# A change to a kernel

A Trainium2 kernel in raw Bass. Each change is traced through the code before it is run; then its result is given, and at the end why.

## The inputs

From the reference program:

~~~python
kernel_name = 'mk_adj_resnorm_d4_adj_r2_0f46ea'
~~~

The reference program's inputs, by name, type and shape:

~~~text
x: float32 [32, 256, 128]
adj: float32 [256, 256]
L0_gnn_bias_in: float32 [256, 128]
L0_gnn_bias_out: float32 [256, 128]
L0_gnn_gate_w_in: float32 [128, 1]
L0_gnn_gate_b_in: float32 [256, 1]
L0_gnn_gate_w_out: float32 [128, 1]
L0_gnn_gate_b_out: float32 [256, 1]
L0_gnn_loop_gate: float32 [128, 1]
L1_gnn_W1: float32 [256, 128]
L1_gnn_b1: float32 [256]
L1_gnn_g1: float32 [256]
L1_gnn_be1: float32 [256]
L1_gnn_W2: float32 [128, 256]
L1_gnn_b2: float32 [128]
L1_gnn_g2: float32 [128]
L1_gnn_be2: float32 [128]
L2_gnn_W: float32 [128, 128]
L2_gnn_a: float32 [256, 1]
L3_gnn_Wg0: float32 [128, 128]
L3_gnn_bg0: float32 [128]
L3_gnn_Wg1: float32 [128, 128]
L3_gnn_bg1: float32 [128]
L3_gnn_Wih: float32 [4, 512, 128]
L3_gnn_Whh: float32 [4, 512, 128]
L3_gnn_bih: float32 [4, 512]
L3_gnn_bhh: float32 [4, 512]
~~~

## The kernel

This version passes the check below. Parts that the changes do not touch are left out, as marked.

~~~python
from contextlib import ExitStack
import concourse.bass as bass
import numpy as np
from concourse import mybir
from concourse.alu_op_type import AluOpType as ALU
F32 = mybir.dt.float32
ACT = mybir.ActivationFunctionType
AX = mybir.AxisListType
P = 128
BATCH, NODES, FEAT = 32, 256, 128
NC = NODES // P
GB = 4
GROUPS = BATCH // GB
TILES = NC * GB
COLS = GB * NODES
HID = 256
HC = HID // P
BANK = 512
SKIPS = 4
EPS = 1e-5
SLOPE = 0.2
MASKED = -1e30
STEPS = [(1, 0, 0, NODES // 2), (1, 0, NODES // 2, NODES // 2)]
for _p in range(2, SKIPS + 1):
    STEPS += [(_p, _s, 0, NODES // _p) for _s in range(_p)]
NSTEP = len(STEPS)
# ... lines 27 to 36 left out
EARLY = {}
# ... lines 38 to 42 left out
LATER = {}
# ... lines 44 to 49 left out
def build(nc, x, xt, adj, early_in, later_in, lstm_w, out):
    ctx = ExitStack()
    with ctx:
        def sb(name, shape):
            return ctx.enter_context(nc.sbuf_tensor(name, [P] + shape, F32))
        def sem(name):
            return ctx.enter_context(nc.semaphore(name))
        def reach(eng, s, n):
            if isinstance(n, int) and n <= 0:
                return
            eng.wait_ge(s, n)
        X1 = sb("X1", [GROUPS, TILES * P])
        HB = sb("HB", [HC, GROUPS * COLS])
        O2T = HB[:, 0, :]
        late = HB[:, 1, :].rearrange("p (k n) -> p k n", k=4)
        MS, E1, E2 = (late[:, k, :].rearrange("p (t n) -> p t n", n=NODES) for k in range(3))
        PT = MS
        HS = late[:, 3, 0:2 * BANK].rearrange("p (k n) -> p k n", k=2)
        ZF = late[:, 3, 2 * BANK:4 * BANK]
# ... lines 69 to 75 stand in the diff
        X2T = one_a
# ... lines 77 to 83 stand in the diff
        X2 = sb("X2", [TILES * P])
        Y = sb("Y", [TILES * P])
        V2 = Y
        WH = sb("WH", [TILES, P + 2])
        HT = sb("HT", [2, COLS])
        raw = sb("raw", [8, BANK])
        raw_f = raw[:]
        XT = raw[:, 0:4, :].rearrange("p (k r) n -> p k (r n)", k=2)
        TG = [raw_f[:, q, :] for q in range(4)]
        TC, CA, CF, CELL = (raw_f[:, 4 + q, :] for q in range(4))
        WT = sb("WT", [2, SKIPS * 4, P])
        ident = sb("ident", [P])
        AD = sb("AD", [2, NC, NODES])
        ADJ, ADJT = AD[:, 0], AD[:, 1]
        AHT = sb("AHT", [NC, NODES])
        SUMS = sb("SUMS", [NODES])
        ones = sb("ones", [P])
        NEG = sb("NEG", [NC, NODES])
        early = sb("early", [NEARLY])
        later = sb("later", [NLATER])
        def first(name):
            at, n = EARLY[name]
            return early[:, at:at + n]
        def rest(name):
            at, n = LATER[name]
            return later[:, at:at + n]
        GW = first("GW")
# ... lines 111 to 121 left out
        GZ = sb("GZ", [TILES, 4])
        GT = sb("GT", [TILES, 4])
        GG = sb("GG", [TILES, 4])
        GS = sb("GS", [TILES])
        ST1 = sb("ST1", [HC, GROUPS * 2, 6])
# ... lines 127 to 148 stand in the diff
        x_in = [x_in0, x_in1]
        sent = [sent0, sent1]
        KEPT = 16 * GROUPS // 2
        setup_pe, setup_dve, setup_step, deg_ok, dinv_ok = (
            sem(n) for n in ("setup_pe", "setup_dve", "setup_step", "deg_ok", "dinv_ok"))
        gate_ps, gate_z, gate_t, gate_g, gate_s = (
            sem(n) for n in ("gate_ps", "gate_z", "gate_t", "gate_g", "gate_s"))
        agg0_ps, loop_ok, bias_a, bias_b, bias_ok, mix1, mix2, mix3 = (
            sem(n) for n in ("agg0_ps", "loop_ok", "bias_a", "bias_b", "bias_ok", "mix1", "mix2", "mix3"))
        ln = [{s: sem(f"ln{k}_{s}") for s in ("stats", "sum", "dif", "sqd", "mean", "m2", "var", "rstd", "out")} for k in range(4)]
        agg1_ps, agg1_ok, hid_ps, hid_ok, hid_st = (
# ... lines 160 to 178 stand in the diff
        ORDER = [(c, b) for c in range(NC) for b in range(GB)]
        def col(name, k=0, n=1):
            at = LATER[name][0] + k
            return later[:, at:at + n]
        def steps_view(buf, k):
            nw = STEPS[k][3]
            return buf[:, 0:nw * GB].rearrange("p (w b) -> p w b", b=GB)
        def ht_view(par, k):
            p, s, t0, nw = STEPS[k]
            span = HT[:, par, t0 * GB:(t0 + nw * p) * GB]
            return span.rearrange("p (w q b) -> p w q b", q=p, b=GB)[:, :, s, :]
        def by_batch(buf):
            return buf.rearrange("p (n b) -> p b n", b=GB)
# ... lines 192 to 197 stand in the diff
            def load(g, par):
                reach(sp, mix3, g - 1)
                sp.dma_start(XIN[:, par], x[g]).then_inc(x_in[par], 16)
                sp.dma_start(XT[:, par], xt[g]).then_inc(x_in[par], 16)
            def keep(g, par):
                sp.wait_ge(ln[0]["out"], TILES * (g + 1))
                sp.dma_start(X1[:, g, :], X1S[:, par]).then_inc(sent[par], 16)
# ... lines 205 to 210 left out
            with sp.Fori(0, GROUPS // 2 - 1) as i:
# ... lines 212 to 216 left out
            def store(g, par):
                sp.wait_ge(ln[3]["out"], TILES * (g + 1))
                sp.dma_start(out[g], OUT[:, par]).then_inc(sent[par], 16)
# ... lines 220 to 222 left out
            for par in range(2):
                sp.wait_ge(sent[par], KEPT + 16 * GROUPS // 2)
        @block.gpsimd
        def _(pool):
            pool.memset(ident[:], 0.0).then_inc(ident0, 1)
# ... lines 228 to 234 left out
            def rstd(k, kk, g):
                pool.wait_ge(ln[k]["var"], g + 1)
                pool.tensor_tensor(RSD[kk][:], VAR[kk][:], pw[:], ALU.pow).then_inc(ln[k]["rstd"], 1)
            def block0(g):
# ... lines 239 to 243 left out
                reach(pool, mix2, g)
                v = V[:].rearrange("p (c b d) -> p c b d", c=NC, b=GB)
                v2 = V2[:].rearrange("p (c b d) -> p c b d", c=NC, b=GB)
                pool.tensor_tensor(v, wide(0), gate(0), ALU.mult).then_inc(bias_a, 1)
                pool.tensor_tensor(v2, wide(1), gate(1), ALU.mult).then_inc(bias_b, 1)
                pool.wait_ge(bias_a, g + 1)
                pool.wait_ge(bias_b, g + 1)
                pool.tensor_tensor(V[:], V[:], V2[:], ALU.add).then_inc(bias_ok, 1)
                rstd(0, 0, g)
            pool.wait_ge(early_ok, 16)
            block0(0)
            with pool.Fori(1, GROUPS) as g:
                block0(g)
            for k in range(2):
# ... lines 258 to 276 stand in the diff
                pe.wait_ge(ident_ok, 1)
                pe.wait_ge(zero_ok, 2)
                for m in range(NC):
                    pe.matmul(Q[1][:, 0:NODES], ones[:], ADJT[:, m, :], start=(m == 0), stop=(m == NC - 1))
                pe.wait_ge(later_ok, 16)
                pe.matmul(Q[2][:, 0:P + 1], WTR, AR, start=True, stop=True).then_inc(setup_pe, 1)
                pe.wait_ge(setup_dve, 1)
                for c in range(NC):
                    for m in range(NC):
                        mm = pe.transpose(PA[:, m * NODES + c * P:m * NODES + (c + 1) * P], AN[:, c, m * P:(m + 1) * P], ident[:])
                mm.then_inc(setup_pe, 1)
            pe.wait_ge(adj_in, 16)
            def block0(g, par):
                pe.wait_ge(x_in[par], (g - par) * 16 + 32)
                reach(pe, mix1, TILES * g)
                for n in range(NC):
                    for m in range(NC):
                        mm = pe.matmul(PB[:, n * BANK:(n + 1) * BANK], ADJT[:, m, n * P:(n + 1) * P],
                                       XIN[:, par, m * BANK:(m + 1) * BANK], start=(m == 0), stop=(m == NC - 1))
                mm.then_inc(agg0_ps, 1)
# ... lines 297 to 299 left out
                for c, b in ORDER:
                    t = c * GB + b
                    mm = pe.matmul(Q[3][:, t * 4:t * 4 + 4], turned(XT[:, par], c, b), GW, start=True, stop=True)
                mm.then_inc(gate_ps, 1)
            def block1(g, par):
                pe.wait_ge(ln[0]["out"], TILES * (g + 1))
                if isinstance(g, int) and g == 0:
                    pe.wait_ge(setup_dve, 2)
                for b in range(GB):
                    for m in range(NC):
                        mm = pe.matmul(PA[:, b * NODES:(b + 1) * NODES], tile(X1S[:, par], m, b), AHT[:, m, :],
                                       start=(m == 0), stop=(m == NC - 1))
                mm.then_inc(agg1_ps, 1)
# ... lines 313 to 322 left out
            with pe.Fori(1, GROUPS // 2) as i:
# ... lines 324 to 328 left out
            def output1(g):
                pe.wait_ge(act_ok, 2 * (g + 1))
                for q in range(2):
                    reach(pe, out2_ok, 2 * g)
                    for h in range(HC):
                        mm = pe.matmul(Q[q][:], W2T[:, h, :], HB[:, h, bass.ds(g * COLS + q * BANK, BANK)],
                                       start=(h == 0), stop=(h == HC - 1))
                    mm.then_inc(out2_ps, 1)
# ... lines 337 to 362 stand in the diff
                for b in range(GB):
# ... lines 364 to 380 stand in the diff
                            mm = pe.matmul(AB[b][:, c * NODES:c * NODES + P + 2],
# ... lines 382 to 408 stand in the diff
                                       start=(m == 0), stop=(m == NC - 1))
                mm.then_inc(h1_ps, 1)
            def lstm_x(g, par, k):
                p, s, _, nw = STEPS[k]
                if k == 0:
                    pe.wait_ge(h1_ok, g + 1)
                elif s == 0 and p > 1:
                    pe.wait_ge(h_ok, NSTEP * g + LAST_BEFORE[p] + 1)
                for q in gates_of(k):
                    before = max((j for (kk, qq), j in GATE_AT.items() if qq == q and kk < k), default=None)
                    last = max(j for (kk, qq), j in GATE_AT.items() if qq == q)
                    reach(pe, g_ok, NGATE * g + before + 1 if before is not None else NGATE * (g - 1) + last + 1)
                    mm = pe.matmul(steps_view(Q[q], k), WT[:, 0, (p - 1) * 4 + q, :], ht_view(par, k),
                                   start=True, stop=(s == 0))
                    if s == 0:
                        mm.then_inc(g_ps, 1)
            def lstm_h(g, k):
                p, s, _, nw = STEPS[k]
                if s == 0:
                    return
                pe.wait_ge(h_ok, NSTEP * g + k)
                for q in gates_of(k):
                    pe.matmul(Q[q][:, 0:nw * GB], WT[:, 1, (p - 1) * 4 + q, :], HS[:, (k - 1) % 2, 0:nw * GB],
# ... lines 432 to 468 stand in the diff
                act.wait_ge(gate_z, g + 1)
                act.activation(GT[:], GZ[:], ACT.Tanh, scale=0.5).then_inc(gate_t, 1)
                act.wait_ge(gate_g, g + 1)
                reach(act, mix1, TILES * g)
                for c, b in ORDER:
                    t = c * GB + b
                    act.activation(tile(U, c, b), tile(XIN[:, par], c, b), ACT.Copy,
                                   scale=GG[:, t, 2:3]).then_inc(loop_ok, 1)
            def block1(g):
                act.wait_ge(agg1_ps, g + 1)
                reach(act, hid_ps, 4 * g)
                act.activation(AG[:], PA[:], ACT.Copy).then_inc(agg1_ok, 1)
                for r in range(4):
                    q, h = divmod(r, HC)
                    act.wait_ge(hid_ps, 4 * g + r + 1)
                    act.activation(HB[:, h, bass.ds(g * COLS + q * BANK, BANK)], Q[r % 2][:], ACT.Copy).then_inc(hid_ok, 1)
# ... lines 485 to 487 left out
            with act.Fori(1, GROUPS // 2) as i:
# ... lines 489 to 493 left out
            with act.Fori(0, GROUPS) as g:
                for h in range(HC):
                    v = HB[:, h, bass.ds(g * COLS, COLS)]
                    act.activation(v, v, ACT.Relu, bias=BN[:, 2, h:h + 1], scale=BN[:, 1, h:h + 1]).then_inc(act_ok, 1)
            def a_turned(g):
                act.wait_ge(x2t_ps, g + 1)
                reach(act, wh_ps, NC * g)
                act.activation(X2T[:], PA[:], ACT.Copy).then_inc(x2t_ok, 1)
            def a_projected(g, c):
                act.wait_ge(wh_ps, NC * g + c + 1)
                reach(act, att_ps, GB * g)
# ... lines 505 to 518 stand in the diff
                reach(act, y0_ps, g)
                act.activation(S0T[:], PA[:], ACT.Copy).then_inc(sp_ok, 1)
            def a_relu(g):
                act.wait_ge(y0_ok, g + 1)
                act.activation(H0T[:], H0T[:], ACT.Relu).then_inc(h0_ok, 1)
            def lstm(g, k):
                p, s, _, nw = STEPS[k]
                n = nw * GB
                j = NSTEP * g + k
                for q in gates_of(k):
                    act.wait_ge(g_ps, NGATE * g + GATE_AT[k, q] + 1)
                    reach(act, h_ok, j)
                    act.activation(TG[q][:, 0:n], Q[q][:, 0:n], ACT.Tanh, scale=0.5 if q == G else 0.25,
# ... lines 532 to 552 stand in the diff
            def done(ins):
                count[0] += 1
                ins.then_inc(setup_step, 1)
                dve.wait_ge(setup_step, count[0])
            dve.memset(WH[:], 1.0).then_inc(zero_ok, 1)
# ... lines 558 to 561 left out
            for c in range(NC):
                s = slice(c * P, (c + 1) * P)
                done(dve.tensor_tensor_reduce(DGS, ADJ[:, c, s], ident[:], 1.0, 0.0, ALU.mult, ALU.add, deg[:, 2, c:c + 1]))
            done(dve.tensor_reduce(deg[:, 0, :], ADJ, AX.X, ALU.add))
            done(dve.tensor_reduce(deg[:, 1, :], ADJT, AX.X, ALU.add))
            dve.tensor_tensor(deg[:, 0, :], deg[:, 0, :], deg[:, 1, :], ALU.add).then_inc(deg_ok, 1)
            dve.wait_ge(deg_ok, 1)
            dve.scalar_tensor_tensor(out=deg[:, 3, :], in0=deg[:, 0, :], scalar=1.0, in1=deg[:, 2, :],
                                     op0=ALU.add, op1=ALU.subtract).then_inc(deg_ok, 1)
            dve.tensor_scalar(NEG[:], ADJ, 0.0, MASKED, ALU.is_equal, ALU.mult).then_inc(masks_ok, 1)
# ... lines 572 to 583 left out
            def setup_late():
# ... lines 585 to 594 left out
                dve.tensor_scalar(AHT[:, 1, :], PA[:, NODES:2 * NODES], dinv[:, 1:2], None, ALU.mult).then_inc(setup_dve, 1)
            def norm_stats(k, kk, z, g):
                for t in range(TILES):
                    dve.bn_stats(STL[kk][:, t, :], z[:, t * P:(t + 1) * P]).then_inc(ln[k]["stats"], 1)
                dve.wait_ge(ln[k]["stats"], TILES * (g + 1))
                dve.tensor_tensor(SUM[kk][:], STL[kk][:, :, 1:3], STL[kk][:, :, 4:6], ALU.add).then_inc(ln[k]["sum"], 1)
                dve.tensor_tensor(DIF[kk][:], STL[kk][:, :, 1], STL[kk][:, :, 4], ALU.subtract).then_inc(ln[k]["dif"], 1)
                dve.wait_ge(ln[k]["dif"], g + 1)
                dve.tensor_tensor(SQD[kk][:], DIF[kk][:], DIF[kk][:], ALU.mult).then_inc(ln[k]["sqd"], 1)
                dve.wait_ge(ln[k]["sum"], g + 1)
                dve.tensor_scalar(MEAN[kk][:], SUM[kk][:, :, 0], 0.5, None, ALU.mult).then_inc(ln[k]["mean"], 1)
                dve.wait_ge(ln[k]["sqd"], g + 1)
                dve.scalar_tensor_tensor(out=SQD[kk][:], in0=SQD[kk][:], scalar=P / 4.0, in1=SUM[kk][:, :, 1],
                                         op0=ALU.mult, op1=ALU.add).then_inc(ln[k]["m2"], 1)
                dve.wait_ge(ln[k]["m2"], g + 1)
                dve.tensor_scalar(VAR[kk][:], SQD[kk][:], 1.0 / P, EPS, ALU.mult, ALU.add).then_inc(ln[k]["var"], 1)
            def norm_apply(k, kk, z, to, g):
                dve.wait_ge(ln[k]["rstd"], g + 1)
                for t in range(TILES):
                    dve.tensor_scalar(to[:, t * P:(t + 1) * P], z[:, t * P:(t + 1) * P], MEAN[kk][:, t:t + 1],
                                      RSD[kk][:, t:t + 1], ALU.subtract, ALU.mult).then_inc(ln[k]["out"], 1)
            def block0(g, par):
# ... lines 617 to 635 left out
                dve.scalar_tensor_tensor(out=Z[:], in0=Z[:], scalar=0.0, in1=XIN[:, par], op0=ALU.max,
                                         op1=ALU.add).then_inc(mix3, 1)
# ... lines 638 to 642 left out
            def block1(g):
                for r in range(4):
                    q, h = divmod(r, HC)
                    dve.wait_ge(hid_ok, 4 * g + r + 1)
                    dve.bn_stats(ST1[:, h, bass.ds(g * 2 + q, 1), :].rearrange("p a s -> p (a s)"), HB[:, h, bass.ds(g * COLS + q * BANK, BANK)]).then_inc(hid_st, 1)
# ... lines 648 to 661 left out
            def batch_norm(k, stats, n, bias, gamma, beta):
# ... lines 663 to 666 left out
                then(dve.tensor_tensor(mean, BNM[:, 0:n, 0], bias, ALU.add))
                dve.tensor_scalar(var, BNM[:, 0:n, 1], EPS, None, ALU.add).then_inc(bn_var, 1)
                then(dve.tensor_tensor(sh, bias, mean, ALU.subtract))
                dve.wait_ge(bn_rstd, k + 1)
                then(dve.tensor_tensor(rs, rs, gamma, ALU.mult))
                then(dve.tensor_tensor(sh, sh, rs, ALU.mult))
                dve.tensor_tensor(sh, sh, beta, ALU.add).then_inc(bn_ok, 1)
# ... lines 674 to 676 left out
            with dve.Fori(0, GROUPS) as g:
                for q in range(2):
                    dve.wait_ge(out2_ps, 2 * g + 1 + q)
                    dve.tensor_copy(O2T[:, bass.ds(g * COLS + q * BANK, BANK)], Q[q][:]).then_inc(out2_ok, 1)
                for q in range(2):
                    dve.wait_ge(out2_ok, 2 * g + 1 + q)
                    dve.bn_stats(ST2[:, bass.ds(g * 2 + q, 1), :].rearrange("p a s -> p (a s)"), O2T[:, bass.ds(g * COLS + q * BANK, BANK)]).then_inc(out2_st, 1)
# ... lines 684 to 740 stand in the diff
                dve.scalar_tensor_tensor(out=H0T[:].rearrange("p (b n) -> p b n", b=GB),
                                         in0=SUMS[:].unsqueeze(1).broadcast_to([P, GB, NODES]), scalar=rest("bg0"),
                                         in1=PB[:].rearrange("p (b n) -> p b n", b=GB),
                                         op0=ALU.mult, op1=ALU.add).then_inc(y0_ok, 1)
            def a_biased1(g):
                dve.wait_ge(y1_ps, g + 1)
                reach(dve, h1_ps, g)
                dve.tensor_tensor(Y[:].rearrange("p (t d) -> p t d", d=P), PB[:].rearrange("p (t d) -> p t d", d=P),
                                  BG1.unsqueeze(1).broadcast_to([P, TILES, P]), ALU.add).then_inc(y1_ok, 1)
            def a_hidden(g, par):
                dve.wait_ge(h1_ps, g + 1)
                reach(dve, ht_ps, g - 1)
                dve.tensor_scalar(by_batch(HT[:, par]), PA[:].rearrange("p (b n) -> p b n", b=GB), 0.0, 2.0,
                                  ALU.max, ALU.mult).then_inc(h1_ok, 1)
            def lstm(g, par, k):
                p, s, _, nw = STEPS[k]
                n = nw * GB
                j = NSTEP * g + k
                gate = NGATE * g
                dve.wait_ge(g_ok, gate + GATE_AT[k, G] + 1)
                target = CELL if s == 0 else CA
                reach(dve, tc_ok, j) if s == 0 else None
                dve.scalar_tensor_tensor(out=target[:, 0:n], in0=TG[I][:, 0:n], scalar=1.0, in1=TG[G][:, 0:n],
                                         op0=ALU.add, op1=ALU.mult).then_inc(cell_ok if s == 0 else ca_ok, 1)
                if s > 0:
                    f = FORGETS[NSTEP] * g + FORGETS[k] + 1
                    dve.wait_ge(g_ok, gate + GATE_AT[k, F] + 1)
                    dve.wait_ge(cell_ok, j)
                    dve.scalar_tensor_tensor(out=CF[:, 0:n], in0=TG[F][:, 0:n], scalar=1.0, in1=CELL[:, 0:n],
                                             op0=ALU.add, op1=ALU.mult).then_inc(cf_ok, 1)
                    dve.wait_ge(ca_ok, f)
                    dve.wait_ge(cf_ok, f)
                    dve.scalar_tensor_tensor(out=CELL[:, 0:n], in0=CF[:, 0:n], scalar=0.5, in1=CA[:, 0:n],
                                             op0=ALU.mult, op1=ALU.add).then_inc(cell_ok, 1)
                dve.wait_ge(g_ok, gate + GATE_AT[k, O] + 1)
                dve.wait_ge(tc_ok, j + 1)
                if s == p - 1:
                    to = ht_view(par, k)
                else:
# ... lines 780 to 817 stand in the diff
           L3_gnn_Whh, L3_gnn_bih, L3_gnn_bhh):
    import concourse.bacc as bacc
    from concourse.bass_utils import run_bass_kernel_spmd
    def columns(v, n):
        return np.asarray(v).reshape(n, P).T
# ... lines 823 to 854 left out
~~~

## The check

Each version is built for the chip and then run in the instruction-level simulator with its race detector on. The run must end, and the outputs must be finite and agree with the reference within bounds. A version can fail by a data race, a semaphore race, a deadlock, NaN or inf, wrong values, a read of memory that it has not written, or a refusal by the build. The simulator fills memory that was never written with NaN and refuses most reads of bytes that still belong to an earlier tile.

## Change 1, to the kernel above

~~~diff
--- before.py
+++ after.py
@@ -69,7 +69,8 @@
         AN = late[:, 0, 0:BANK].rearrange("p (c n) -> p c n", c=NC)
         DGS = late[:, 2, 0:P]
         two_a = sb("two_a", [2, TILES * P])
-        XIN = X3 = two_a
+        XIN = two_a
+        Z2 = two_a[:, 0]
         two_b = sb("two_b", [2, TILES * P])
         X1S = OUT = two_b
         one_a = sb("one_a", [COLS])
@@ -77,7 +78,7 @@
         one_b = sb("one_b", [COLS])
         AG = S0T = one_b
         one_c = sb("one_c", [COLS])
-        U = YT = one_c
+        U = one_c
         one_d = sb("one_d", [COLS])
         V = H0T = one_d
         Z = sb("Z", [TILES * P])
@@ -127,22 +128,23 @@
         ST2 = sb("ST2", [GROUPS * 2, 6])
         BN = sb("BN", [8, HC])
         BNM = sb("BNM", [HC, 2])
-        STL = [sb(f"STL{k}", [TILES, 6]) for k in range(2)]
-        SUM = [sb(f"SUM{k}", [TILES, 2]) for k in range(2)]
-        DIF = [sb(f"DIF{k}", [TILES]) for k in range(2)]
-        SQD = [sb(f"SQD{k}", [TILES]) for k in range(2)]
-        MEAN = [sb(f"MEAN{k}", [TILES]) for k in range(2)]
-        VAR = [sb(f"VAR{k}", [TILES]) for k in range(2)]
-        RSD = [sb(f"RSD{k}", [TILES]) for k in range(2)]
+        STL = [sb(f"STL{k}", [TILES, 6]) for k in range(3)]
+        SUM = [sb(f"SUM{k}", [TILES, 2]) for k in range(3)]
+        DIF = [sb(f"DIF{k}", [TILES]) for k in range(3)]
+        SQD = [sb(f"SQD{k}", [TILES]) for k in range(3)]
+        MEAN = [sb(f"MEAN{k}", [TILES]) for k in range(3)]
+        VAR = [sb(f"VAR{k}", [TILES]) for k in range(3)]
+        RSD = [sb(f"RSD{k}", [TILES]) for k in range(3)]
         MX = sb("MX", [TILES])
         ZM = sb("ZM", [TILES])
         MM = sb("MM", [TILES])
-        EB = sb("EB", [2, TILES])
+        EB = sb("EB", [TILES])
+        S4 = sb("S4", [TILES])
         RD = sb("RD", [TILES])
         PA = ctx.enter_context(nc.psum_tensor("PA", [P, 2 * BANK], F32))
         PB = ctx.enter_context(nc.psum_tensor("PB", [P, 2 * BANK], F32))
         Q = [ctx.enter_context(nc.psum_tensor(f"Q{k}", [P, BANK], F32)) for k in range(4)]
-        AB = [PA[:, 0:BANK], PA[:, BANK:], PB[:, 0:BANK], PB[:, BANK:]]
+        AB = [PB[:, 0:BANK], PB[:, BANK:], PA[:, 0:BANK], PA[:, BANK:]]
         (adj_in, early_ok, later_ok, lstm_in, x_in0, x_in1, sent0, sent1,
          ident0, ident_ok, exponent_ok, zero_ok, masks_ok) = (sem(n) for n in (
              "adj_in", "early_ok", "later_ok", "lstm_in", "x_in0", "x_in1", "sent0", "sent1", "ident0", "ident_ok", "exponent_ok", "zero_ok", "masks_ok"))
@@ -160,19 +162,21 @@
             sem(n) for n in ("agg1_ps", "agg1_ok", "hid_ps", "hid_ok", "hid_st"))
         bn_step, bn_var, bn_rstd, bn_ok = (sem(n) for n in ("bn_step", "bn_var", "bn_rstd", "bn_ok"))
         act_ok, out2_ps, out2_ok, out2_st = (sem(n) for n in ("act_ok", "out2_ps", "out2_ok", "out2_st"))
-        (yt_ok, y_ps, z1_ok, x2t_ps, x2t_ok, s2_ps, wh_ps, wh_ok, max_ok, eb_a, eb_b, eb_ok, exps_ok,
+        (yt_ok, y_ps, z1_ok, x2t_ps, x2t_ok, s2_ps, wh_ps, wh_ok, max_ok, s4_ok, eb_a, eb_b, eb_ok, lin_ok, exps_ok,
          e_ok, et_ps, pt_ok, att_ps, rd_ok, z2_ok, sp_ps, sp_ok, y0_ps, y0_ok, h0_ok, y1_ps,
          y1_ok, h1_ps, h1_ok, ht_ps, zf_ok) = (sem(n) for n in (
-             "yt_ok", "y_ps", "z1_ok", "x2t_ps", "x2t_ok", "s2_ps", "wh_ps", "wh_ok", "max_ok", "eb_a",
-             "eb_b", "eb_ok", "exps_ok", "e_ok", "et_ps", "pt_ok", "att_ps", "rd_ok", "z2_ok", "sp_ps",
+             "yt_ok", "y_ps", "z1_ok", "x2t_ps", "x2t_ok", "s2_ps", "wh_ps", "wh_ok", "max_ok", "s4_ok", "eb_a",
+             "eb_b", "eb_ok", "lin_ok", "exps_ok", "e_ok", "et_ps", "pt_ok", "att_ps", "rd_ok", "z2_ok", "sp_ps",
              "sp_ok", "y0_ps", "y0_ok", "h0_ok", "y1_ps", "y1_ok", "h1_ps", "h1_ok", "ht_ps",
              "zf_ok"))
-        max_due = sem("max_due")
         g_ps, g_ok, ca_ok, cf_ok, cell_ok, tc_ok, h_ok = (
             sem(n) for n in ("g_ps", "g_ok", "ca_ok", "cf_ok", "cell_ok", "tc_ok", "h_ok"))
         def tile(buf, c, b):
             t = c * GB + b
             return buf[:, t * P:(t + 1) * P]
+        def tile_of(buf, g, c, b):
+            at = (c * GB + b) * P
+            return buf[:, g, at:at + P]
         def turned(buf, c, b):
             at = b * NODES + c * P
             return buf[:, at:at + P]
@@ -192,6 +196,11 @@
         def pairs(run, first, count):
             assert count % 2 == 0
             return first, count // 2, run
+        def upto(n):
+            return min(n, GROUPS)
+        def slots(slot):
+            for s in range(GROUPS + 3):
+                slot(s, s % 2, s < GROUPS, 1 <= s < GROUPS + 1, 2 <= s < GROUPS + 2, s >= 3)
         block = ctx.enter_context(nc.Block())
         @block.sync
         def _(sp):
@@ -258,19 +267,31 @@
                 pool.wait_ge(bn_var, k + 1)
                 n = HC if k == 0 else 1
                 pool.tensor_tensor(BN[:, 1 + 3 * k, 0:n], BN[:, 3 * k, 0:n], pw[:, 0:n], ALU.pow).then_inc(bn_rstd, 1)
-            def slot(g, front, tail):
-                if tail:
-                    rstd(3, 1, g - 2)
-                if front:
-                    rstd(1, 0, g)
-                    rstd(2, 0, g)
-            slot(0, True, False)
-            slot(1, True, False)
-            with pool.Fori(1, GROUPS // 2) as i:
-                for par in range(2):
-                    slot(i * 2 + par, True, True)
-            slot(GROUPS, False, True)
-            slot(GROUPS + 1, False, True)
+            pool.wait_ge(yt_ok, 1)
+            for g in range(1, GROUPS):
+                o2 = O2T[:, g * COLS:(g + 1) * COLS]
+                pool.tensor_scalar(o2, o2, BN[:, 4, 0:1], BN[:, 5, 0:1], ALU.mult, ALU.add).then_inc(yt_ok, 1)
+            def tail(g, par):
+                rstd(3, 2, g)
+                pool.wait_ge(ln[3]["rstd"], g + 1)
+                pool.wait_ge(sent[par], KEPT + (g - par) * 8)
+                for t in range(TILES):
+                    pool.tensor_scalar(OUT[:, par, t * P:(t + 1) * P], ZF[:, t * P:(t + 1) * P], MEAN[2][:, t:t + 1],
+                                       RSD[2][:, t:t + 1], ALU.subtract, ALU.mult).then_inc(ln[3]["out"], 1)
+            def weights(g):
+                for b in range(GB):
+                    pool.wait_ge(lin_ok, GB * g + b + 1)
+                    reach(pool, et_ps, GB * g)
+                    pool.tensor_tensor(E1[:, b:TILES:GB], E2[:, b:TILES:GB], MS[:, 2 * b:2 * b + 2], ALU.add).then_inc(e_ok, 1)
+            def slot(s, par, A, B, L, T):
+                if A:
+                    rstd(1, 0, s)
+                if T:
+                    tail(s - 3, 1 - par)
+                if A:
+                    weights(s)
+                    rstd(2, 1, s)
+            slots(slot)
         @block.tensor
         def _(pe):
             def setup():
@@ -337,26 +358,26 @@
             output1(0)
             with pe.Fori(1, GROUPS) as g:
                 output1(g)
-            def a_residual(g, par):
+            def a_residual(g):
                 pe.wait_ge(yt_ok, g + 1)
-                reach(pe, h1_ok, g)
+                reach(pe, z2_ok, TILES * g)
                 for c, b in ORDER:
-                    mm = pe.transpose(tile(PA, c, b), turned(YT, c, b), ident[:])
+                    at = g * COLS + b * NODES + c * P
+                    mm = pe.transpose(tile(PA, c, b), O2T[:, at:at + P], ident[:])
                 mm.then_inc(y_ps, 1)
-            def a_turn(g, par):
+            def a_turn(g):
                 pe.wait_ge(ln[1]["out"], TILES * (g + 1))
-                pe.wait_ge(z1_ok, g + 1)
+                reach(pe, sp_ok, g)
                 for c, b in ORDER:
                     mm = pe.transpose(turned(PA, c, b), tile(X2, c, b), ident[:])
                 mm.then_inc(x2t_ps, 1)
-            def a_scores(g, par):
+            def a_scores(g):
                 pe.wait_ge(x2t_ok, g + 1)
-                reach(pe, y1_ok, g)
+                reach(pe, y0_ok, g)
                 for q in range(2):
                     mm = pe.matmul(PB[:, q * BANK:(q + 1) * BANK], WA2[:], X2T[:, q * BANK:(q + 1) * BANK],
                                    start=True, stop=True)
                 mm.then_inc(s2_ps, 1)
-                a_project(g, 0)
             def a_project(g, c):
                 if c:
                     pe.wait_ge(wh_ok, NC * g + c)
@@ -364,17 +385,21 @@
                     mm = pe.matmul(PA[:, b * NODES:b * NODES + P + 1], turned(X2T, c, b), WX, start=True, stop=True)
                 mm.then_inc(wh_ps, 1)
             def a_turn_e(g):
-                pe.wait_ge(wh_ok, NC * (g + 1))
-                pe.wait_ge(max_ok, TILES * (g + 1))
                 for b in range(GB):
-                    pe.wait_ge(e_ok, GB * g + b + 1)
+                    pe.wait_ge(exps_ok, GB * g + b + 1)
+                    if b == 0:
+                        pe.wait_ge(max_ok, TILES * (g + 1))
+                        reach(pe, y1_ok, g)
+                    if b == 2:
+                        pe.wait_ge(wh_ok, NC * (g + 1))
+                        reach(pe, h1_ok, g)
                     for c in range(NC):
                         for m in range(NC):
                             at = m * NODES + c * P
                             mm = pe.transpose(AB[b][:, at:at + P], E1[:, c * GB + b, m * P:(m + 1) * P], ident[:])
                     mm.then_inc(et_ps, 1)
-            def a_attend(g):
-                for b in range(GB):
+            def a_attend(g, batches):
+                for b in batches:
                     pe.wait_ge(pt_ok, GB * g + b + 1)
                     for c in range(NC):
                         for m in range(NC):
@@ -382,27 +407,30 @@
                                            PT[:, 2 * b + m, c * P:(c + 1) * P], WH[:, m * GB + b, :],
                                            start=(m == 0), stop=(m == NC - 1))
                     mm.then_inc(att_ps, 1)
-            def a_spread0(g, par):
+            def a_spread0(g):
                 pe.wait_ge(ln[2]["out"], TILES * (g + 1))
-                pe.wait_ge(z2_ok, TILES * (g + 1))
+                pe.wait_ge(z1_ok, upto(g + 2))
                 for b in range(GB):
                     for m in range(NC):
-                        mm = pe.matmul(PA[:, b * NODES:(b + 1) * NODES], tile(X3[:, par], m, b), ADJT[:, m, :],
+                        mm = pe.matmul(PA[:, b * NODES:(b + 1) * NODES], tile_of(X1, g, m, b), ADJT[:, m, :],
                                        start=(m == 0), stop=(m == NC - 1))
                 mm.then_inc(sp_ps, 1)
             def a_weigh0(g):
                 pe.wait_ge(sp_ok, g + 1)
+                reach(pe, zf_ok, g - 1)
                 for q in range(2):
                     mm = pe.matmul(PB[:, q * BANK:(q + 1) * BANK], WG[:, 0, :], S0T[:, q * BANK:(q + 1) * BANK],
                                    start=True, stop=True)
                 mm.then_inc(y0_ps, 1)
             def a_weigh1(g):
                 pe.wait_ge(h0_ok, g + 1)
+                pe.wait_ge(max_ok, upto(g + 2) * TILES)
                 for c, b in ORDER:
                     mm = pe.matmul(tile(PB, c, b), turned(H0T, c, b), WG[:, 1, :], start=True, stop=True)
                 mm.then_inc(y1_ps, 1)
             def a_spread1(g):
                 pe.wait_ge(y1_ok, g + 1)
+                pe.wait_ge(wh_ok, upto(g + 2) * NC)
                 for b in range(GB):
                     for m in range(NC):
                         mm = pe.matmul(PA[:, b * NODES:(b + 1) * NODES], tile(Y, m, b), ADJT[:, m, :],
@@ -432,37 +460,50 @@
                               start=False, stop=True).then_inc(g_ps, 1)
             def t_turn(g, par):
                 pe.wait_ge(h_ok, NSTEP * (g + 1))
-                if not isinstance(g, int) or g + 2 < GROUPS + 2:
-                    reach(pe, y1_ok, g + 2 if not isinstance(g, int) else min(g + 2, GROUPS))
+                pe.wait_ge(z2_ok, upto(g + 3) * TILES)
+                reach(pe, y1_ok, upto(g + 2)) if g + 3 >= GROUPS else None
                 for c, b in ORDER:
                     mm = pe.transpose(tile(PB, c, b), by_batch(HT[:, par])[:, b, c * P:(c + 1) * P], ident[:])
                 mm.then_inc(ht_ps, 1)
-            def slot(g, par, front, lstm, tail):
-                run = [lambda: a_residual(g, par), lambda: a_turn(g, par), lambda: a_scores(g, par),
-                       lambda: a_project(g, 1), lambda: a_turn_e(g), lambda: a_attend(g),
-                       lambda: a_spread0(g, par), lambda: a_weigh0(g), None,
-                       lambda: a_weigh1(g), lambda: a_spread1(g)]
-                if tail:
-                    t_turn(g - 2, par)
-                for k in range(NSTEP):
-                    if lstm:
-                        lstm_x(g - 1, 1 - par, k)
-                    if front:
-                        if k == 2:
-                            pe.wait_ge(zf_ok, g - 1) if tail else None
-                        if run[k]:
-                            run[k]()
-                    if lstm:
-                        lstm_h(g - 1, k)
+            def slot(s, par, A, B, L, T):
+                def x(k):
+                    lstm_x(s - 2, par, k) if L else None
+                def h(k):
+                    lstm_h(s - 2, k) if L else None
+                x(0)
+                a_residual(s) if A else None
+                x(1)
+                t_turn(s - 3, 1 - par) if T else None
+                a_spread0(s - 1) if B else None
+                x(2)
+                a_weigh0(s - 1) if B else None
+                x(3)
+                a_turn(s) if A else None
+                h(3)
+                if A:
+                    a_scores(s)
+                    a_project(s, 0)
+                x(4)
+                a_project(s, 1) if A else None
+                x(5)
+                h(5)
+                x(6)
+                a_weigh1(s - 1) if B else None
+                h(6)
+                a_spread1(s - 1) if B else None
+                x(7)
+                x(8)
+                a_turn_e(s) if A else None
+                h(8)
+                x(9)
+                a_attend(s, (0, 1)) if A else None
+                h(9)
+                x(10)
+                a_attend(s, (2, 3)) if A else None
+                h(10)
             pe.wait_ge(bn_ok, 2)
             pe.wait_ge(lstm_in, 16)
-            slot(0, 0, True, False, False)
-            slot(1, 1, True, True, False)
-            with pe.Fori(1, GROUPS // 2) as i:
-                for par in range(2):
-                    slot(i * 2 + par, par, True, True, True)
-            slot(GROUPS, 0, False, True, True)
-            slot(GROUPS + 1, 1, False, False, True)
+            slots(slot)
         @block.scalar
         def _(act):
             def block0(g, par):
@@ -505,14 +546,22 @@
                 reach(act, eb_ok, 2 * g)
                 act.activation(WH[:, c * GB:(c + 1) * GB, 0:P + 1],
                                PA[:].rearrange("p (b n) -> p b n", b=GB)[:, :, 0:P + 1], ACT.Copy).then_inc(wh_ok, 1)
-            def a_exps(g):
-                act.wait_ge(eb_ok, 2 * (g + 1))
-                reach(act, et_ps, GB * g)
-                for b in range(GB):
+            def a_lin(g, batches):
+                act.wait_ge(s4_ok, g + 1)
+                act.wait_ge(max_ok, TILES * (g + 1))
+                reach(act, e_ok, GB * g)
+                for b in batches:
                     for c in range(NC):
                         t = c * GB + b
-                        act.activation(E1[:, t], MS[:, 2 * b + c], ACT.Exp, bias=EB[:, 0, t:t + 1])
-                        e = act.activation(E2[:, t], MS[:, 2 * b + c], ACT.Exp, bias=EB[:, 1, t:t + 1], scale=SLOPE)
+                        e = act.activation(E2[:, t], MS[:, 2 * b + c], ACT.Relu, bias=S4[:, t:t + 1], scale=4.0)
+                    e.then_inc(lin_ok, 1)
+            def a_exps(g, batches):
+                act.wait_ge(eb_ok, g + 1)
+                for b in batches:
+                    act.wait_ge(e_ok, GB * g + b + 1)
+                    for c in range(NC):
+                        t = c * GB + b
+                        e = act.activation(E1[:, t], E1[:, t], ACT.Exp, bias=EB[:, t:t + 1], scale=SLOPE)
                     e.then_inc(exps_ok, 1)
             def a_spread(g):
                 act.wait_ge(sp_ps, g + 1)
@@ -532,21 +581,32 @@
                                    bias=BL[:, p - 1, q:q + 1]).then_inc(g_ok, 1)
                 act.wait_ge(cell_ok, j + 1)
                 act.activation(TC[:, 0:n], CELL[:, 0:n], ACT.Tanh, scale=0.5).then_inc(tc_ok, 1)
-            def slot(g, front, lst, tail):
-                run = {1: lambda: a_turned(g), 2: lambda: a_projected(g, 0), 3: lambda: a_projected(g, 1),
-                       4: lambda: a_exps(g), 6: lambda: a_spread(g), 8: lambda: a_relu(g)}
-                for k in range(NSTEP):
-                    if front and k in run:
-                        run[k]()
-                    if lst:
-                        lstm(g - 1, k)
+            def slot(s, par, A, B, L, T):
+                def cell(k):
+                    lstm(s - 2, k) if L else None
+                cell(0)
+                cell(1)
+                a_spread(s - 1) if B else None
+                cell(2)
+                a_relu(s - 1) if B else None
+                a_turned(s) if A else None
+                cell(3)
+                a_projected(s, 0) if A else None
+                cell(4)
+                a_projected(s, 1) if A else None
+                cell(5)
+                a_lin(s, (0, 1, 2)) if A else None
+                cell(6)
+                if A:
+                    a_lin(s, (3,))
+                    a_exps(s, (0, 1))
+                cell(7)
+                a_exps(s, (2, 3)) if A else None
+                cell(8)
+                cell(9)
+                cell(10)
             act.wait_ge(bn_ok, 2)
-            slot(0, True, False, False)
-            slot(1, True, True, False)
-            with act.Fori(1, GROUPS // 2) as i:
-                for par in range(2):
-                    slot(i * 2 + par, True, True, True)
-            slot(GROUPS, False, True, True)
+            slots(slot)
         @block.vector
         def _(dve):
             count = [0]
@@ -684,57 +744,50 @@
             dve.wait_ge(out2_st, 2 * GROUPS)
             batch_norm(1, [ST2[:].rearrange("p a s -> p (a s)")], 1, col("b2"), col("g2"), col("be2"))
             dve.wait_ge(bn_ok, 2)
-            def a_scaled(g, par):
-                reach(dve, y_ps, g)
-                dve.tensor_scalar(YT[:], O2T[:, g * COLS:(g + 1) * COLS] if isinstance(g, int) else O2T[:, bass.ds(g * COLS, COLS)],
-                                  BN[:, 4, 0:1], BN[:, 5, 0:1], ALU.mult, ALU.add).then_inc(yt_ok, 1)
-            def a_sum1(g, par):
+            o2 = O2T[:, 0:COLS]
+            dve.tensor_scalar(o2, o2, BN[:, 4, 0:1], BN[:, 5, 0:1], ALU.mult, ALU.add).then_inc(yt_ok, 1)
+            def a_sum1(g):
                 dve.wait_ge(y_ps, g + 1)
                 dve.tensor_tensor(Z[:], PA[:], X1[:, g, :], ALU.add).then_inc(z1_ok, 1)
                 dve.wait_ge(z1_ok, g + 1)
                 norm_stats(1, 0, Z, g)
-                norm_apply(1, 0, Z, X2, g)
             def a_max(g):
                 dve.wait_ge(s2_ps, g + 1)
                 reach(dve, att_ps, GB * g)
-                dve.memset(ZM[:], 0.0).then_inc(max_due, 1)
                 for b in range(GB):
                     for c in range(NC):
                         t = c * GB + b
                         dve.tensor_tensor_reduce(MS[:, 2 * b + c], PB[:, b * NODES:(b + 1) * NODES], NEG[:, c], 1.0, -3e38,
                                                  ALU.add, ALU.max, MX[:, t:t + 1]).then_inc(max_ok, 1)
             def a_bias(g):
-                s1 = WH[:, :, P]
                 dve.wait_ge(wh_ok, NC * (g + 1))
                 dve.wait_ge(max_ok, TILES * (g + 1))
-                dve.wait_ge(max_due, g + 1)
+                s1 = WH[:, :, P]
+                reach(dve, lin_ok, GB * g)
+                dve.tensor_scalar(S4[:], s1, 4.0, None, ALU.mult).then_inc(s4_ok, 1)
                 dve.tensor_tensor(ZM[:], MX[:], s1, ALU.add).then_inc(eb_a, 1)
                 dve.wait_ge(eb_a, g + 1)
                 dve.scalar_tensor_tensor(out=MM[:], in0=ZM[:], scalar=SLOPE, in1=ZM[:], op0=ALU.mult, op1=ALU.max).then_inc(eb_b, 1)
                 dve.wait_ge(eb_b, g + 1)
                 reach(dve, exps_ok, GB * g)
-                dve.tensor_tensor(EB[:, 0], s1, MM[:], ALU.subtract).then_inc(eb_ok, 1)
-                dve.scalar_tensor_tensor(out=EB[:, 1], in0=s1, scalar=SLOPE, in1=MM[:], op0=ALU.mult,
+                dve.scalar_tensor_tensor(out=EB[:], in0=s1, scalar=SLOPE, in1=MM[:], op0=ALU.mult,
                                          op1=ALU.subtract).then_inc(eb_ok, 1)
-            def a_weights(g):
-                for b in range(GB):
-                    dve.wait_ge(exps_ok, GB * g + b + 1)
-                    dve.tensor_tensor(E1[:, b:TILES:GB], E1[:, b:TILES:GB], E2[:, b:TILES:GB], ALU.max).then_inc(e_ok, 1)
-                for b in range(GB):
+            def a_weights(g, batches):
+                for b in batches:
                     dve.wait_ge(et_ps, GB * g + b + 1)
                     dve.tensor_copy(PT[:, 2 * b:2 * b + 2].rearrange("p m n -> p (m n)"), AB[b]).then_inc(pt_ok, 1)
-            def a_sum2(g, par):
-                for b in range(GB):
+            def a_sum2(g, batches):
+                for b in batches:
                     dve.wait_ge(att_ps, GB * g + b + 1)
                     dve.reciprocal(RD[:, 2 * b:2 * b + 2], AB[b].rearrange("p (c n) -> p c n", c=NC)[:, :, P + 1]).then_inc(rd_ok, 1)
                     dve.wait_ge(rd_ok, GB * g + b + 1)
                     for c in range(NC):
-                        dve.scalar_tensor_tensor(out=tile(Z, c, b), in0=AB[b][:, c * NODES:c * NODES + P],
+                        dve.scalar_tensor_tensor(out=tile(Z2, c, b), in0=AB[b][:, c * NODES:c * NODES + P],
                                                  scalar=RD[:, 2 * b + c:2 * b + c + 1], in1=tile(X2, c, b),
                                                  op0=ALU.mult, op1=ALU.add).then_inc(z2_ok, 1)
+            def a_norm2(g):
                 dve.wait_ge(z2_ok, TILES * (g + 1))
-                norm_stats(2, 0, Z, g)
-                norm_apply(2, 0, Z, X3[:, par], g)
+                norm_stats(2, 1, Z2, g)
             def a_biased0(g):
                 dve.wait_ge(y0_ps, g + 1)
                 reach(dve, y1_ps, g)
@@ -780,38 +833,47 @@
                     to = steps_view(HS[:, k % 2], k)
                 dve.scalar_tensor_tensor(out=to, in0=steps_view(TG[O], k), scalar=1.0, in1=steps_view(TC, k),
                                          op0=ALU.add, op1=ALU.mult).then_inc(h_ok, 1)
-            def t_sum(g, par):
+            def t_sum(g):
                 dve.wait_ge(ht_ps, g + 1)
-                dve.scalar_tensor_tensor(out=ZF[:], in0=PB[:], scalar=0.5, in1=X3[:, par], op0=ALU.mult,
+                reach(dve, ln[3]["out"], TILES * g)
+                dve.scalar_tensor_tensor(out=ZF[:], in0=PB[:], scalar=0.5, in1=X1[:, g, :], op0=ALU.mult,
                                          op1=ALU.add).then_inc(zf_ok, 1)
+            def t_norm(g):
                 dve.wait_ge(zf_ok, g + 1)
-                norm_stats(3, 1, ZF, g)
-            def t_norm(g, par):
-                dve.wait_ge(sent[par], KEPT + (g - par) * 8)
-                norm_apply(3, 1, ZF, OUT[:, par], g)
-            def slot(g, par, front, lst, tail):
-                run = [lambda: a_sum1(g, par), None, lambda: a_max(g), lambda: a_bias(g), lambda: a_weights(g),
-                       lambda: a_sum2(g, par), None, lambda: a_biased0(g), None, lambda: a_biased1(g),
-                       lambda: a_hidden(g, par)]
-                if front:
-                    a_scaled(g, par)
-                if tail:
-                    t_sum(g - 2, par)
-                    t_norm(g - 2, par)
-                for k in range(NSTEP):
-                    if front and run[k]:
-                        run[k]()
-                    if lst:
-                        lstm(g - 1, 1 - par, k)
+                norm_stats(3, 2, ZF, g)
+            def slot(s, par, A, B, L, T):
+                def cell(k):
+                    lstm(s - 2, par, k) if L else None
+                norm_apply(2, 1, Z2, X1[:, s - 1], s - 1) if B else None
+                cell(0)
+                a_sum1(s) if A else None
+                cell(1)
+                norm_apply(1, 0, Z, X2, s) if A else None
+                t_sum(s - 3) if T else None
+                cell(2)
+                a_biased0(s - 1) if B else None
+                t_norm(s - 3) if T else None
+                cell(3)
+                a_max(s) if A else None
+                cell(4)
+                a_bias(s) if A else None
+                cell(5)
+                a_biased1(s - 1) if B else None
+                cell(6)
+                a_hidden(s - 1, 1 - par) if B else None
+                cell(7)
+                a_weights(s, (0, 1)) if A else None
+                cell(8)
+                a_weights(s, (2, 3)) if A else None
+                cell(9)
+                a_sum2(s, (0, 1)) if A else None
+                cell(10)
+                if A:
+                    a_sum2(s, (2, 3))
+                    a_norm2(s)
             for par in range(2):
                 dve.wait_ge(sent[par], KEPT)
-            slot(0, 0, True, False, False)
-            slot(1, 1, True, True, False)
-            with dve.Fori(1, GROUPS // 2) as i:
-                for par in range(2):
-                    slot(i * 2 + par, par, True, True, True)
-            slot(GROUPS, 0, False, True, True)
-            slot(GROUPS + 1, 1, False, False, True)
+            slots(slot)
 def kernel(x, adj, L0_gnn_bias_in, L0_gnn_bias_out, L0_gnn_gate_w_in, L0_gnn_gate_b_in, L0_gnn_gate_w_out,
            L0_gnn_gate_b_out, L0_gnn_loop_gate, L1_gnn_W1, L1_gnn_b1, L1_gnn_g1, L1_gnn_be1, L1_gnn_W2, L1_gnn_b2,
            L1_gnn_g2, L1_gnn_be2, L2_gnn_W, L2_gnn_a, L3_gnn_Wg0, L3_gnn_bg0, L3_gnn_Wg1, L3_gnn_bg1, L3_gnn_Wih,
~~~

### Trace

1. Hunks in order.
- Aliases: `X3` is dropped, `Z2 = two_a[:, 0]`, and `U` loses its alias `YT`.
- Statistics lists go from 2 to 3 entries. `EB` becomes `[TILES]` and `S4` is new. `AB` now starts with the PB banks.
- Semaphores: `s4_ok` and `lin_ok` are added, `max_due` is removed. Helpers `tile_of`, `upto` and `slots` are added.
- Pool: scales O2T for groups 1 to 7, then runs `tail` (writes OUT), `weights` (writes E1) and the rstd calls.
- PE: waits change in a_residual, a_turn, a_scores, a_turn_e, a_attend, a_spread0, a_weigh0/1, a_spread1 and t_turn; the slot order is new.
- ACT: `a_lin` is new, `a_exps` is rewritten in place on E1, and the slot is new.
- DVE: a_scaled becomes one in-place op. a_max, a_bias, a_weights, a_sum2, a_norm2, t_sum and the slot change.

2. Aliases and space. The third statistics set adds (48 + 16 + 5·8)·4 = 416 bytes per partition. `EB` gives back 32 and `S4` takes 32. Growth is small. The semaphore count rises by one net.

3. Slots. There are GROUPS + 3 = 11 slots. Slot s runs A on group s, B on s-1, L on s-2 and T on s-3. In slot 0 only A runs; in slot 1, A(1) and B(0); slot 5 has all four; slot 10 has T(7) only. Parities: `lstm(s - 2, par)` has parity s%2; `a_hidden(s - 1, 1 - par)` and `t_turn(s - 3, 1 - par)` share the other half of HT. The write waits `reach(dve, ht_ps, g - 1)`, which for g = s-1 is s-2 and covers group s-3. That closes HT.

4. Scaled O2T. DVE does group 0 and increments `yt_ok` to 1. Pool waits `yt_ok` 1, then raises it to 8, one group at a time. PE waits `yt_ok >= g + 1`. Can two engines' increments satisfy one wait? The pool's first increment is behind the DVE's, so value g+1 means group g. Both operands and the `BN` scalars are in SBUF, legal for GpSimd, and `BN` is ordered through DVE's `bn_ok` wait.

5. Attention arithmetic. `a_lin` gives E2 = relu(4·MS + 4·s1). Pool gives E1 = E2 + MS. `a_exps` uses scale 0.2 and bias 0.2·s1 − MM, so the exponent is 0.2z + 0.8·relu(z) − MM, the leaky slope. A masked entry gives E2 = 0 and E1 near -1e30, whose exponential is 0. The tile index t = c·GB + b matches `b:TILES:GB` against `2*b:2*b+2`. The values agree.

6. Slot 0, group 0, walked. PE a_residual: `yt_ok` 1, writes PA, `y_ps` 1. DVE a_sum1: Z, `z1_ok` 1, statistics; pool `rstd(1, 0, 0)`; DVE norm_apply writes X2, `ln[1]["out"]` 8. PE a_turn waits for 8, which lies behind DVE's read of PA. ACT a_turned gives `x2t_ok` 1. PE a_scores writes PB, and a_project(0,0) raises `wh_ps` to 1. ACT a_projected(0,0) has `reach(act, eb_ok, 2 * g)` with g = 0, so no wait; `wh_ok` 1. PE a_project(0,1), then `wh_ok` 2. DVE a_max raises `max_ok` to 8.

7. Rest of slot 0. DVE a_bias: `s4_ok` 1, `eb_a` 1, `eb_b` 1, `eb_ok` 1. ACT a_lin raises `lin_ok` to 4, pool weights `e_ok` to 4, and ACT a_exps waits `eb_ok >= 1` and raises `exps_ok` to 4. PE a_turn_e writes AB[0], AB[1] in PB after `max_ok` 8, and AB[2], AB[3] in PA after `wh_ok` 2, so both banks' readers are done. DVE copies PT over MS after `et_ps`; pool's read of MS precedes that through `e_ok`, `exps_ok`, `et_ps`. `att_ps` reaches 4, `z2_ok` 8. Pool `rstd(2, 1, 0)` follows. Slot 0 completes.

8. ZM and the removed `max_due`. ZM is fully written by `MX + s1` under `eb_a` before MM reads it, so the memset was not needed. The wait on `max_due` left with it.

9. Count of `eb_ok`. Before, a_bias had two ops with `.then_inc(eb_ok, 1)`: `EB[:, 0]` and `EB[:, 1]`. The diff removes the first; only `dve.scalar_tensor_tensor(out=EB[:], ...)` increments now. So after group g the count is g+1. `a_exps` was changed to match (`act.wait_ge(eb_ok, g + 1)`). Was the other waiter changed? The context line in a_projected still reads `reach(act, eb_ok, 2 * g)`. The old `a_exps` wait of 2·(g+1) fits the two printed increments, so no unseen third one is implied.

10. Slot 1 by hand, up to that wait.
- DVE: `norm_apply(2, 1, Z2, X1[:, 0], 0)`, with rstd from pool slot 0; `ln[2]["out"]` 8.
- PE: a_residual(1) needs `yt_ok` 2 and `z2_ok` 8, both met. DVE a_sum1(1) gives `z1_ok` 2.
- PE: a_spread0(0) needs `ln[2]["out"]` 8 and `z1_ok >= upto(2)` = 2, met. ACT a_spread gives `sp_ok` 1; PE a_weigh0(0); DVE a_biased0(0) gives `y0_ok` 1; ACT a_relu(0) follows.
- PE: a_turn(1) needs `ln[1]["out"]` 16 and `sp_ok` 1; ACT a_turned(1) needs `wh_ps` 2; PE a_scores(1) needs `y0_ok` 1; a_project(1,0) takes `wh_ps` to 3. All are met.
- ACT a_projected(1,0): `wh_ps >= 3` met, `att_ps >= 4` met, `eb_ok >= 2` against a count of 1.

11. Can the second `eb_ok` increment arrive? It comes from DVE a_bias(1), which starts with `dve.wait_ge(wh_ok, NC * (g + 1))` = 4. `wh_ok` is 2 and rises only in a_projected(1,0) and (1,1), on ACT behind the unmet wait. ACT waits for DVE and DVE for ACT. PE joins at a_project(1,1), `wh_ok >= NC*1 + 1` = 3. Pool waits in weights(1) for `lin_ok >= 5`, and SP for an `ln[3]["out"]` that never comes. The cycle holds on every schedule; no LSTM step has run.

12. Races before that point. Z2's bytes were XIN, whose phase ended before `bn_ok` 2. norm_apply overwrites X1[:, 0] after a_sum1(0), ordered by `z1_ok`. a_weigh0(0) overwrites PB after a_sum2(0)'s reads, by the `z2_ok` wait in a_residual(1). a_max(1) writes MS after `att_ps` 4, so the PT readers are done. Across engines the Trainium skill asks for PSUM to be guarded by bank, and these waits do so. None is open.

13. Remaining places. In `tail`, `KEPT + (g - par) * 8` counts earlier stores of the same parity (g = 2: 64 + 16), correct for OUT. t_sum's X1 read is ordered through a_spread0's wait on `ln[2]["out"]` and then `ht_ps`. Neither is reached.

14. Weighing. The one fault is the stale `2 * g` in a_projected against a count that now advances by one per group. It is certain, and is met at group 1 before any tail work. The forecast is a deadlock among ACT, DVE and PE.

Verdict before the run: it deadlocks (chance of passing: 2 in 100).

### Result

The version deadlocked.

~~~text
DeadlockException: Deadlock detected!
simulate(): machine quiescent with 22 timeline(s) still parked — deadlock:
  Core 0: ACT waits for DVE, DVE waits for ACT.
  The program has branches, so an instruction said to be still to come may never run.
  Core 0: ACT is stuck at I-2743 (Activation, kernel.py:547): eb_ok (Sem192) is 1 and must be >= 2. DVE I-4887 (TensorScalarPtr, kernel.py:773) would add 1, but comes 5 instructions after I-4880, where DVE is stuck; 6 more instructions would add to it.
  Core 0: DVE is stuck at I-4880 (EventSemaphore, just before kernel.py:767): wh_ok (Sem187) is 2 and must be >= 4. ACT I-2743 (Activation, kernel.py:547) would add 1, but ACT is stuck at it; 13 more instructions would add to it.
  Core 0: SP is stuck at I-6631 (FusedRegOps, just before kernel.py:228): ln3_out (Sem166) is 0 and must be >= 8. PL I-244 (TensorScalarPtr, kernel.py:279) would add 1, but comes 22 instructions after I-209, where PL is stuck; 63 more instructions would add to it.
  Core 0: PL is stuck at I-209 (EventSemaphore, just before kernel.
~~~

## Trying a fix

Step 9 of the trace found this fault, and steps 10 and 11 close the cycle. ACT's line shows `eb_ok` at 1 against 2, from `reach(act, eb_ok, 2 * g)` in group 1; DVE's line shows `wh_ok` at 2 against 4. The wait has to count one increment per group.

~~~diff
--- before.py
+++ after.py
@@ -544,5 +544,5 @@
                 act.wait_ge(wh_ps, NC * g + c + 1)
                 reach(act, att_ps, GB * g)
-                reach(act, eb_ok, 2 * g)
+                reach(act, eb_ok, g)
                 act.activation(WH[:, c * GB:(c + 1) * GB, 0:P + 1],
                                PA[:].rearrange("p (b n) -> p b n", b=GB)[:, :, 0:P + 1], ACT.Copy).then_inc(wh_ok, 1)
~~~

With `g` the wait asks for the increment of group g-1, which DVE made one slot earlier, so ACT passes and `wh_ok` reaches 4. That increment follows DVE's last read of `s1`, so WH stays guarded; S4's read is covered by the `s4_ok` wait in a_lin. No printed `eb_ok` wait still counts by two. The risk is a fault in the later slots, LSTM and tail included, that this stop hid; their printed waits appear to close. Chance of passing: 88 in 100.

The patched version passed the check.

The patched version passed, so the recount breaks the cycle of waits in the simulator, and no deadlock or race showed in the later slots; the patched version was not run on a chip. The patch cures the fault: `g` is the exact count left by the earlier groups, so `WH` stays guarded and nothing of the change is given up. No other printed wait on `eb_ok` needs mending.

## Why change 1 failed

The rule follows from the code: a wait's threshold must be reachable from increments that do not depend on that wait. Before the change, `a_bias` raised `eb_ok` twice per group, so `2 * g` asked only for groups already finished, and its second increment came with DVE's last read of the `s1` column of `WH`.

A chip would hang too: the cycle is in the program's own semaphores, and the Trainium skill's page on debugging hangs names an unsatisfiable set of semaphore waits as a cause. The failing version was not run on a chip.

The trace in hindsight. Steps 9 to 11 decided it and hold: the stale count, the first group that meets it, and the closed cycle of ACT and DVE.

Step 1 is false in one detail: it lists `a_attend` among the places where PE's waits change, but its `pe.wait_ge(pt_ok, GB * g + b + 1)` is an unchanged context line, and only the batches it runs over become an argument. The verdict does not rest on it.

The pass of the patched version bears out, in the simulator, the later races and values that steps 4, 5, 12 and 13 closed. Step 9 inferred the absence of a third increment from the old wait, and the count of 1 in the message bears it out.

To carry over. When a change adds or removes an instruction that increments a semaphore, recount every wait on that semaphore, including waits in unchanged context lines on other engines, and try the first group whose threshold is above zero.
